# Retiming of the opening unit (bank warm-up, x differences, seeds) and a new PSUM bank layout for the closing tails

A Trainium2 kernel in Tile, reviewed for correctness before it was run.

## The reference

~~~python
import numpy as np
import jax
import jax.numpy as jnp
def _softmax(x, axis=-1):
    return jax.nn.softmax(x, axis=axis)
def _gelu(x):
    return jax.nn.gelu(x, approximate=True)
def _silu(x):
    return jax.nn.silu(x)
def _sigmoid(x):
    return jax.nn.sigmoid(x)
def _layernorm(x, axis=-1, eps=1e-05):
    m = jnp.mean(x, axis=axis, keepdims=True)
    v = jnp.var(x, axis=axis, keepdims=True)
    return (x - m) / jnp.sqrt(v + eps)
def _scatter_add(tgt, idx, src, axis=0):
    return tgt.at[idx].add(src)
def _segment_sum(src, seg, n):
    return jax.ops.segment_sum(src, seg, n)
kernel_name = 'mk_cond_resid_d1_seqx_r4_d36b50'
def setup_inputs(seed: int=0):
    np.random.seed(seed)
    _w = jnp.asarray
    def _rec_inputs():
        import jax
        import jax.numpy as jnp
        _rk = jax.random.key(seed)
        x = -0.0005207 + 1.001 * jax.random.normal(jax.random.fold_in(_rk, 1), (8, 512, 256), jnp.float32)
        _lenS = 512 - jax.random.randint(jax.random.fold_in(_rk, 7), (8,), 0, max(1, 512 // 4) + 1, jnp.int32)
        _lenS2 = 512 - jax.random.randint(jax.random.fold_in(_rk, 8), (8,), 0, max(1, 512 // 4) + 1, jnp.int32)
        fside_Bx8_0 = jax.random.uniform(jax.random.fold_in(_rk, 11), (8, 8), jnp.float32, 0.0, 0.556406)
        condB_sharedgateprob = jax.random.uniform(jax.random.fold_in(_rk, 12), (8,), jnp.float32, 0.0, 0.794948)
        return (x, fside_Bx8_0, condB_sharedgateprob)
    x, fside_Bx8_0, condB_sharedgateprob = _rec_inputs()
    def _L0_cond_setup():
        import jax, jax.numpy as jnp
        import numpy as np
        E, B, S, D, F = (8, 2, 256, 256, 1024)
        key = jax.random.key(seed)
        ks = jax.random.split(key, 9)
        sc_d = 1.0 / np.sqrt(D)
        sc_f = 1.0 / np.sqrt(F)
        hidden_states = jax.random.normal(ks[0], (B, S, D), dtype=jnp.float32)
        gating_probs = jax.nn.softmax(jax.random.normal(ks[1], (B, E), dtype=jnp.float32), axis=-1)
        shared_gate_prob = jax.nn.sigmoid(jax.random.normal(ks[2], (B, 1), dtype=jnp.float32))
        Wg = jax.random.normal(ks[3], (E, D, F), dtype=jnp.float32) * sc_d
        Wu = jax.random.normal(ks[4], (E, D, F), dtype=jnp.float32) * sc_d
        Wd = jax.random.normal(ks[5], (E, F, D), dtype=jnp.float32) * sc_f
        Sg = jax.random.normal(ks[6], (D, F), dtype=jnp.float32) * sc_d
        Su = jax.random.normal(ks[7], (D, F), dtype=jnp.float32) * sc_d
        Sd = jax.random.normal(ks[8], (F, D), dtype=jnp.float32) * sc_f
        return {'hidden_states': hidden_states, 'gating_probs': gating_probs, 'shared_gate_prob': shared_gate_prob, 'Wg': Wg, 'Wu': Wu, 'Wd': Wd, 'Sg': Sg, 'Su': Su, 'Sd': Sd}
    _L0_cond_all = _L0_cond_setup()
    _L0_cond_in = {k: v for k, v in _L0_cond_all.items() if k in ('Wg', 'Wu', 'Wd', 'Sg', 'Su', 'Sd')}
    del _L0_cond_all
    return {'x': x, 'fside_Bx8_0': fside_Bx8_0, 'condB_sharedgateprob': condB_sharedgateprob, 'L0_cond_Wg': _L0_cond_in['Wg'], 'L0_cond_Wu': _L0_cond_in['Wu'], 'L0_cond_Wd': _L0_cond_in['Wd'], 'L0_cond_Sg': _L0_cond_in['Sg'], 'L0_cond_Su': _L0_cond_in['Su'], 'L0_cond_Sd': _L0_cond_in['Sd']}
def reference(x, fside_Bx8_0, condB_sharedgateprob, L0_cond_Wg, L0_cond_Wu, L0_cond_Wd, L0_cond_Sg, L0_cond_Su, L0_cond_Sd):
    import jax
    import jax.numpy as jnp
    def _L0_cond_ref(hidden_states, gating_probs, shared_gate_prob, Wg, Wu, Wd, Sg, Su, Sd):
        import jax, jax.numpy as jnp
        import numpy as np
        E, B, S, D, F = (8, 2, 256, 256, 1024)
        h = hidden_states
        g = jnp.einsum('bsd,edf->ebsf', h, Wg)
        u = jnp.einsum('bsd,edf->ebsf', h, Wu)
        expert_outs = jnp.einsum('ebsf,efd->ebsd', jax.nn.silu(g) * u, Wd)
        expert_output = jnp.einsum('be,ebsd->bsd', gating_probs, expert_outs)
        shared = jnp.einsum('bsf,fd->bsd', jax.nn.silu(h @ Sg) * (h @ Su), Sd)
        sg = shared_gate_prob[:, :, None]
        return (1.0 - sg) * expert_output + sg * shared
    x = x + _L0_cond_ref(x, fside_Bx8_0, condB_sharedgateprob[:, None], L0_cond_Wg, L0_cond_Wu, L0_cond_Wd, L0_cond_Sg, L0_cond_Su, L0_cond_Sd)
    return x
~~~

## The kernel before

This version passed the check below.

~~~python
from contextlib import ExitStack
import concourse.bass as bass
import concourse.tile as tile
from concourse import mybir
from concourse.bass import ts
from concourse.masks import make_identity
from concourse._compat import with_exitstack
F32 = mybir.dt.float32
AF = mybir.ActivationFunctionType
ALU = mybir.AluOpType
PSUM = bass.MemoryType.PSUM
@with_exitstack
def kernel_body(
    ctx: ExitStack,
    tc: tile.TileContext,
    x: bass.AP,
    gates: bass.AP,
    shared_gate: bass.AP,
    Wg: bass.AP,
    Wu: bass.AP,
    Wd: bass.AP,
    Sg: bass.AP,
    Su: bass.AP,
    Sd: bass.AP,
    out: bass.AP,
):
    nc = tc.nc
    B, S, D = x.shape
    E, _, F = Wg.shape
    P = 128
    NT = S // P
    NE = E + 1
    NI = 4
    GRP = F // (NI * P)
    NH = B // NI
    CI = (0.0, 1.0, -1.0, 2.0)
    PAIRS = ((1, 0), (0, 2), (3, 0), (1, 2), (3, 1), (3, 2))
    STARRED = 3
    OWN = (0, 1, 2, 3)
    const = ctx.enter_context(tc.tile_pool(name="const", bufs=1))
    wpool = ctx.enter_context(tc.tile_pool(name="w", bufs=5))
    atpool = ctx.enter_context(tc.tile_pool(name="at", bufs=3))
    upool = ctx.enter_context(tc.tile_pool(name="u", bufs=3))
    xpool = ctx.enter_context(tc.tile_pool(name="xp", bufs=4))
    vpool = ctx.enter_context(tc.tile_pool(name="v", bufs=3))
    bpool = ctx.enter_context(tc.tile_pool(name="b", bufs=2))
    ppool = ctx.enter_context(tc.tile_pool(name="p", bufs=6))
    ddpool = ctx.enter_context(tc.tile_pool(name="dd", bufs=8))
    hpool = ctx.enter_context(tc.tile_pool(name="h", bufs=11))
    sumpool = ctx.enter_context(tc.tile_pool(name="sum", bufs=8))
    tpool = ctx.enter_context(tc.tile_pool(name="t", bufs=2))
    apool = ctx.enter_context(tc.tile_pool(name="ap", bufs=1))
    zpool = ctx.enter_context(tc.tile_pool(name="z", bufs=6))
    spool = ctx.enter_context(tc.tile_pool(name="s", bufs=4))
    dpool = ctx.enter_context(tc.tile_pool(name="d", bufs=2))
    iopool = ctx.enter_context(tc.tile_pool(name="io", bufs=2))
    dram = ctx.enter_context(
        tc.tile_pool(name="dram", bufs=1, space=bass.MemoryType.DRAM)
    )
    ps_g = ctx.enter_context(tc.tile_pool(name="ps_g", bufs=3, space=PSUM))
    ps_o = ctx.enter_context(tc.tile_pool(name="ps_o", bufs=1, space=PSUM))
    ident = const.tile([P, P], F32, name="ident")
    make_identity(nc, ident)
    gp = nc.gpsimd
    ve = nc.vector
    def weights(e):
        return (Wg[e], Wu[e], Wd[e]) if e < E else (Sg, Su, Sd)
    coef = const.tile([P, NE, B], F32, name="coef")
    gt = const.tile([P, B, E], F32, name="gt")
    sgt = const.tile([P, B], F32, name="sgt")
    def load_gates():
        nc.scalar.dma_start(
            gt.rearrange("p b e -> p (b e)"),
            gates.rearrange("b e -> (b e)").partition_broadcast(P),
        )
        nc.scalar.dma_start(sgt, shared_gate.partition_broadcast(P))
    def make_coef():
        rest = const.tile([P, B], F32, name="rest")
        gp.tensor_scalar(rest, sgt, -1.0, 1.0, ALU.mult, ALU.add)
        for e in range(E):
            gp.tensor_tensor(coef[:, e, :], gt[:, :, e], rest, ALU.mult)
        gp.tensor_copy(coef[:, E, :], sgt)
    scratch = {}
    xhub = {}
    xdram = {}
    turned = [False, False]
    po_next = [0]
    held = [False, False]
    def new_po(name, turns=False):
        k = po_next[0]
        if held[k]:
            k = 1 - k
        if not turns:
            po_next[0] = 1 - k
        return ps_o.tile([P, S], F32, tag=f"po{k}", name=name), k
    def turn(bank, blocks):
        for t, block in enumerate(blocks):
            nc.tensor.transpose(bank[:, ts(t, P)], block, ident)
    def load_rows(pool, tag, b):
        rows = []
        for c in range(2):
            if pool is not iopool:
                t = pool.tile([P, 2, D], F32, tag=tag, name=f"xin{b}_{c}")
            elif c == 0:
                both = pool.tile([P, NT, D], F32, tag=tag, name=f"xin{b}")
            if pool is iopool:
                t = both[:, 2 * c : 2 * c + 2]
            nc.sync.dma_start(
                t, x[b].rearrange("(p t) d -> p t d", t=NT)[:, 2 * c : 2 * c + 2, :]
            )
            rows.append(t)
        return rows
    def squares(a, b, q):
        return a[b].rearrange("s (k q d) -> q s k d", k=2, d=32)[q]
    def load_turned(to, b):
        at = x[b].rearrange("(c r t) d -> r t c d", r=32, t=NT)
        for k in (1, 0):
            for q in range(4):
                nc.sync.dma_start(
                    to[k][ts(q, 32)].rearrange("r (t c d) -> r t c d", t=NT, d=32),
                    at[:, :, :, ts(4 * k + q, 32)],
                )
    def first_products(u, rows):
        xt = xhub[0, 0] = xpool.tile([P, 2, S], F32, tag="x", name="x0_0")
        banks = []
        for k in range(2):
            pt, n = new_po(f"ptx0_0_{k}")
            turned[n] = True
            banks.append(pt)
        for m in range(2):
            u.bank[0, 0, m] = new_bank(u, m, "c00")
        def half(t, c):
            return t.rearrange("d (l t h) -> d l t h", l=4, h=32)[:, :, 2 * c : 2 * c + 2]
        def bring(c, k):
            at = banks[k].rearrange("d (l t h) -> d t h l", l=4, h=32)
            for t in range(2):
                nc.tensor.transpose(at[:, 2 * c + t], rows[c][:, t, ts(k, P)], ident)
            (nc.scalar.copy if k else ve.tensor_copy)(half(xt[:, k], c), half(banks[k], c))
        def product(c, m):
            nc.tensor.matmul(
                half(u.bank[0, 0, m], c), u.raw[0][:, m, 0], half(xt[:, 0], c),
                start=c == 0, stop=True, skip_group_check=True,
            )
        bring(0, 0)
        bring(0, 1)
        product(0, 0)
        bring(1, 0)
        product(0, 1)
        bring(1, 1)
        product(1, 0)
        product(1, 1)
    def turn_x(h, rows):
        for i in range(1, NI):
            xt = xpool.tile([P, 2, S], F32, tag="x", name=f"x{h}_{i}")
            for n_, k in enumerate((1, 0)):
                pt, n = new_po(f"ptx{h}_{i}_{k}")
                at = pt.rearrange("d (l t h) -> d t h l", l=4, h=32)
                for t in range(NT):
                    nc.tensor.transpose(at[:, t], rows[i][t // 2][:, t % 2, ts(k, P)], ident)
                turned[n] = True
                if k == 1:
                    nc.scalar.copy(xt[:, 1], pt)
                else:
                    ve.scalar_tensor_tensor(
                        xt[:, 0], xt[:, 1], -CI[i], pt, ALU.mult, ALU.add
                    )
                if n_ == 1:
                    xhub[h, i] = xt
                yield
    def prepare(h):
        def tile_of(name):
            return iopool.tile([P, 2, S], F32, tag="io", name=f"{name}{h}")
        for i in range(NI):
            to = xdram[h, i] = dram.tile([P, 2, S], F32, tag=f"xd{h}_{i}", name=f"xd{h}_{i}")
            rows = [
                zpool.tile([P, S], F32, tag="z", name=f"xin{i}_{k}_{h}") for k in range(2)
            ]
            load_turned(rows, NI * h + i)
            yield
            yield
            both = tile_of(f"xt{i}_")
            for k in (1, 0):
                ve.transpose(both[:, k], rows[k])
                if k == 0 and CI[i] != 0.0:
                    ve.scalar_tensor_tensor(
                        both[:, 0], both[:, 1], -CI[i], both[:, 0], ALU.mult, ALU.add
                    )
                yield
            yield
            for k in (1, 0):
                nc.sync.dma_start(to[:, k], both[:, k])
            yield
        for p, (i, j) in enumerate(PAIRS):
            d = CI[i] - CI[j]
            to = dram.tile([P, 3, S], F32, tag=f"xs{h}_{p}", name=f"xs{h}_{p}")
            at = {}
            for n in (i, j):
                at[n] = tile_of(f"f{p}_{n}_")
                nc.sync.dma_start(at[n], xdram[h, n])
            yield
            yield
            v, B_i, B_j = at[i][:, 0], at[i][:, 1], at[j][:, 1]
            gp.tensor_tensor(v, v, at[j][:, 0], ALU.subtract)
            if d != 1.0:
                gp.tensor_scalar(v, v, 1.0 / d, 0.0, ALU.mult, ALU.add)
            yield
            gp.tensor_tensor(B_j, v, B_j, ALU.add)
            yield
            gp.tensor_tensor(B_i, v, B_i, ALU.add)
            yield
            yield
            yield
            for k, made in enumerate((v, B_j, B_i)):
                nc.sync.dma_start(to[:, k], made)
            scratch[h, p] = to
            yield
    def load_x(h, i):
        xhub[h, i] = xpool.tile([P, 2, S], F32, tag="x", name=f"x{h}_{i}")
        nc.sync.dma_start(xhub[h, i], xdram[h, i])
    def x_difference(u, p):
        i, j = PAIRS[p]
        v = vpool.tile([P, S], F32, tag="v", name=f"v{u.name}_{p}")
        if (u.h, p) not in scratch:
            d = CI[i] - CI[j]
            made = ve.tensor_sub(v, xhub[u.h, i][:, 0], xhub[u.h, j][:, 0])
            if p >= 2:
                tc.keep_in_program_order(made)
            if d != 1.0:
                nc.scalar.mul(v, v, 1.0 / d)
        else:
            nc.sync.dma_start(v, scratch[u.h, p][:, 0])
        u.V[p] = v
    def x_sums(u, p):
        i, j = PAIRS[p]
        v = u.V[p]
        b = bpool.tile([P, 2, S], F32, tag="b", name=f"b{u.name}_{p}")
        if (u.h, p) not in scratch:
            made = ve.tensor_add(b[:, 0], v, xhub[u.h, j][:, 1])
            if p:
                tc.keep_in_program_order(made)
            (gp if p < 5 else ve).tensor_tensor(b[:, 1], v, xhub[u.h, i][:, 1], ALU.add)
            scratch[u.h, p] = dram.tile(
                [P, 3, S], F32, tag=f"xs{u.h}_{p}", name=f"xs{u.h}_{p}"
            )
            u.store.append((scratch[u.h, p], v, b))
        else:
            nc.sync.dma_start(b, scratch[u.h, p][:, 1:3])
        u.VB[p] = b
    def store_forms(u):
        for to, v, b in u.store:
            nc.sync.dma_start(to[:, 0], v)
            nc.sync.dma_start(to[:, 1:3], b)
        u.store = []
    def touch_banks():
        banks = [
            pool.tile([P, S], F32, tag=tag, name=f"touch{tag}{k}")
            for pool, tag, n in ((ps_g, "g0", 3), (ps_g, "g1", 3), (ps_o, "po0", 1), (ps_o, "po1", 1))
            for k in range(n)
        ]
        zero = zpool.tile([P, 2 * S], mybir.dt.bfloat16, tag="z", name="zero")[:, :S]
        ve.memset(zero, 0.0)
        warm = const.tile([P, 1], F32, name="warm")
        nc.scalar.activation(warm, ident[:, 0:1], AF.Silu)
        for bank in banks:
            nc.tensor.matmul(bank, zero[:, 0:P], zero, start=True, stop=True)
    class Unit:
        pass
    units = []
    for h in range(NH):
        for e in range(NE):
            for g in range(GRP):
                u = Unit()
                u.n, u.h, u.e, u.g = len(units), h, e, g
                u.opens = e == 0 and g == 0
                u.closes = e == NE - 1 and g == GRP - 1
                u.name = f"{h}_{e}_{g}"
                u.raw, u.at, u.U, u.W, u.V, u.VB = {}, {}, {}, {}, {}, {}
                u.Ps, u.Ds, u.f, u.bank, u.h_ = {}, {}, {}, {}, {}
                u.sg, u.rows, u.cols, u.X, u.store = {}, {}, {}, {}, []
                u.sums = []
                u.ad, u.Ud, u.Wd = {}, {}, {}
                units.append(u)
    def load_w(u, i, queue=nc.sync):
        if i not in u.raw:
            u.raw[i] = wpool.tile([P, 2, 2, P], F32, tag="w", name=f"w{u.name}_{i}")
        t = u.raw[i]
        for m in range(2):
            queue.dma_start(
                t[:, m],
                weights(u.e)[m][:, ts(NI * u.g + i, P)].rearrange(
                    "(k p) f -> p k f", p=P
                ),
            )
    def doubles(u, i):
        u.at[i] = atpool.tile([P, 2, P], F32, tag="at", name=f"at{u.name}_{i}")
        tc.keep_in_program_order(nc.scalar.mul(u.at[i], u.raw[i][:, :, 0], CI[i]))
        u.a2 = dpool.tile([P, NI, P], F32, tag="a2", name=f"a2{u.name}", bufs=1)
        tc.keep_in_program_order(nc.scalar.mul(u.a2, u.raw_d[:, :, 0:P], 2.0))
    def make_at(u, i):
        raw = u.raw[i]
        if CI[i] == 0.0:
            u.at[i] = raw[:, :, 1]
            return
        if i in u.at:
            gp.tensor_tensor(u.at[i], u.at[i], raw[:, :, 1], ALU.add)
            return
        t = atpool.tile([P, 2, P], F32, tag="at", name=f"at{u.name}_{i}")
        at_of(t, CI[i], raw[:, :, 0], raw[:, :, 1])
        u.at[i] = t
    def at_of(t, c, a, A):
        if c == -1.0:
            gp.tensor_tensor(t, A, a, ALU.subtract)
        else:
            gp.tensor_tensor(t, a, A, ALU.add)
            if c == 2.0:
                gp.tensor_tensor(t, t, a, ALU.add)
    def w_difference(u, p):
        i, j = PAIRS[p]
        U = upool.tile([P, 2, P], F32, tag="u", name=f"u{u.name}_{p}")
        gp.tensor_tensor(U, u.at[i], u.at[j], ALU.subtract)
        u.U[p] = U
    def w_sums(u, p):
        i, j = PAIRS[p]
        d = CI[i] - CI[j]
        W = bpool.tile([P, 2, 2, P], F32, tag="wb", name=f"wb{u.name}_{p}")
        a = [u.raw[k][:, :, 0] for k in (i, j)]
        if d != 1.0:
            for r in range(2):
                nc.scalar.mul(W[:, r], a[r], d)
                a[r] = W[:, r]
        gp.tensor_tensor(W[:, 0], u.U[p], a[0], ALU.subtract)
        gp.tensor_tensor(W[:, 1], a[1], u.U[p], ALU.subtract)
        u.W[p] = W
    def load_d(u):
        t = dpool.tile([P, NI, D], F32, tag="wd", name=f"wd{u.name}")
        r0 = NI * u.g * P
        nc.sync.dma_start(
            t, weights(u.e)[2][r0 : r0 + NI * P].rearrange("(c p) d -> p c d", p=P)
        )
        u.raw_d = t
    def make_ad(u):
        a, A = u.raw_d[:, :, 0:P], u.raw_d[:, :, P : 2 * P]
        t = dpool.tile([P, NI - 1, P], F32, tag="ad", name=f"ad{u.name}")
        if u.n == 0:
            u.a2 = dpool.tile([P, NI, P], F32, tag="a2", name=f"a2{u.name}", bufs=1)
        for i in range(NI):
            u.ad[i] = A[:, i]
            if CI[i] != 0.0:
                u.ad[i] = t[:, i - 1]
                if CI[i] == 2.0 and u.n:
                    gp.tensor_tensor(u.ad[i], u.a2[:, i], A[:, i], ALU.add)
                else:
                    at_of(u.ad[i], CI[i], a[:, i], A[:, i])
        if u.n == 0:
            nc.scalar.mul(u.a2, a, 2.0)
    def d_forms(u, p):
        i, j = PAIRS[p]
        lo, hi = min(i, j), max(i, j)
        U = upool.tile([P, P], F32, tag="ud", name=f"ud{u.name}_{p}", bufs=6)
        gp.tensor_tensor(U, u.ad[i], u.ad[j], ALU.subtract)
        W = upool.tile([P, 2, P], F32, tag="wd", name=f"wd{u.name}_{p}", bufs=6)
        at, d = U.unsqueeze(1).to_broadcast([P, 2, P]), CI[i] - CI[j]
        for c, a in ((2.0, u.a2), (1.0, u.raw_d)):
            if d >= c:
                gp.tensor_tensor(W, at, a[:, lo : hi + 1 : hi - lo, 0:P], ALU.subtract)
                at, d = W, d - c
        u.Ud[p] = U
        u.Wd[p] = {lo: W[:, 0], hi: W[:, 1]}
    def new_bank(u, m, name, spare=False):
        if spare and u.n == 0:
            turned[m] = False
            return ps_o.tile([P, S], F32, tag=f"po{m}", name=f"{name}{m}_{u.name}")
        return ps_g.tile([P, S], F32, tag=f"g{m}", name=f"{name}{m}_{u.name}")
    def finish(u, m, i, j, bank):
        if m == 0:
            s = spool.tile([P, S], F32, tag="sg", name=f"sg{i}{j}_{u.name}")
            nc.scalar.activation(s, bank, AF.Silu)
            u.sg[i, j] = s
        else:
            b = NI * u.h + j
            t = hpool.tile([P, S], F32, tag="h", name=f"h{i}{j}_{u.name}")
            ve.scalar_tensor_tensor(
                t, u.sg[i, j], coef[:, u.e, b : b + 1], bank, ALU.mult, ALU.mult
            )
            u.h_[i, j] = t
    def P_step(u, i, m):
        if (i, i, m) not in u.bank:
            bank = u.bank[i, i, m] = new_bank(u, m, f"c{i}{i}", i == 3)
            nc.tensor.matmul(
                bank, u.raw[i][:, m, 0], xhub[u.h, i][:, 0], start=True, stop=True
            )
        bank = u.bank[i, i, m]
        if i < 3:
            t = ppool.tile([P, S], F32, tag="p", name=f"P{i}{m}_{u.name}")
            nc.scalar.copy(t, bank)
            u.Ps[i, m] = t
        for p, (k, j) in enumerate(PAIRS):
            if max(k, j) == i:
                o = u.Ps[min(k, j), m]
                t = o
                if i < 3:
                    t = zpool.tile([P, S], F32, tag="z", name=f"f{k}{j}{m}_{u.name}")
                if k == i:
                    ve.tensor_sub(t, o, bank)
                else:
                    ve.tensor_sub(t, bank, o)
                u.f[p, m] = t
    def Q_step(u, i, m):
        bank = u.bank[i, i, m]
        nc.tensor.matmul(
            bank, u.at[i][:, m], xhub[u.h, i][:, 1],
            start=False, stop=True, skip_group_check=True,
        )
        t = ddpool.tile([P, S], F32, tag="dd", name=f"D{i}{m}_{u.name}")
        u.Ds[i, m] = t
        if u.n == 0 and m == 1:
            nc.scalar.copy(t, bank)
        finish(u, m, i, i, bank)
        if u.n or m == 0:
            nc.scalar.copy(t, bank)
    def seed(u, p, ms=(0, 1)):
        i, j = PAIRS[p]
        for m in ms:
            u.bank[j, i, m] = new_bank(u, m, f"c{j}{i}")
            nc.scalar.copy(u.bank[j, i, m], u.f[p, m])
    def R1_step(u, p, m):
        i, j = PAIRS[p]
        bank = u.bank[j, i, m]
        nc.tensor.matmul(
            bank, u.U[p][:, m], u.V[p], start=False, stop=True, skip_group_check=True
        )
        other = new_bank(u, m, f"c{i}{j}")
        u.bank[i, j, m] = other
        ve.tensor_sub(other, u.Ds[j, m], bank)
    def R_step(u, p, m, r):
        i, j = PAIRS[p] if r == 0 else PAIRS[p][::-1]
        bank = u.bank[i, j, m]
        nc.tensor.matmul(
            bank, u.W[p][:, r, m], u.VB[p][:, r],
            start=False, stop=True, skip_group_check=True,
        )
        if r == 1:
            ve.tensor_add(bank, bank, u.Ds[j, m])
        finish(u, m, i, j, bank)
    def h_sums(u, p):
        i, j = PAIRS[p]
        if not starred(u, p):
            return
        u.X[p] = tpool.tile([P, S], F32, tag="t", name=f"X{p}_{u.name}")
        ve.tensor_sub(u.X[p], u.h_[j, i], u.h_[i, j])
        for k, l in ((i, j), (j, i)):
            for which, n in (("rows", k), ("cols", l)):
                u.sums.append((which, n, (k, l)))
    def add_sum(u):
        which, n, at = u.sums.pop(0)
        sums = getattr(u, which)
        first = n not in sums
        if first:
            sums[n] = sumpool.tile([P, S], F32, tag="sum", name=f"{which}{n}_{u.name}")
        gp.tensor_tensor(sums[n], u.h_[n, n] if first else sums[n], u.h_[at], ALU.add)
    def flush_sums(u, which, n):
        while any(w == which and k == n for w, k, _ in u.sums):
            add_sum(u)
    def starred(u, p):
        return u.n + 1 < len(units) or p < STARRED
    def closes(u, p):
        return ending(u) and starred(u, p) or u.n + 2 == len(units) and p >= STARRED
    def ending(u):
        return u.closes and u.h + 1 == NH
    kept = {}
    def keep(u, acc, *keys):
        for key in keys:
            if key in acc:
                kept[key] = dram.tile(
                    [P, S], F32, tag=f"kept{key[0]}{key[1]}", name=f"kept{key[0]}{key[1]}"
                )
                nc.sync.dma_start(kept[key], acc[key])
    def down(u, acc):
        opened = u.closes and u.h + 1 < NH
        def tile_of(key):
            acc[key] = apool.tile(
                [P, S], F32, tag=f"acc{key[0]}{key[1]}", name=f"acc{key[0]}{key[1]}_{u.h}"
            )
            return acc[key]
        def put(key, bank, s, pinned=False):
            if key not in acc:
                if s == 1.0:
                    nc.scalar.copy(tile_of(key), bank)
                else:
                    nc.scalar.mul(tile_of(key), bank, s)
            elif s == 1.0:
                ve.tensor_add(acc[key], bank, acc[key])
            elif s == -1.0:
                ve.tensor_sub(acc[key], acc[key], bank)
            else:
                made = ve.scalar_tensor_tensor(
                    acc[key], bank, s, acc[key], ALU.mult, ALU.add
                )
                if pinned:
                    tc.keep_in_program_order(made)
        def seeded(key, w, b):
            po, k = new_po(f"{key[0]}{key[1]}_{u.name}")
            full = key in acc and not turned[k]
            turned[k] = False
            if full:
                nc.scalar.copy(po, acc[key])
            nc.tensor.matmul(
                po, w, b, start=not full, stop=True, skip_group_check=full
            )
            return po, full
        def carried(key, w, b):
            po, full = seeded(key, w, b)
            if full:
                nc.scalar.copy(acc[key], po)
            else:
                put(key, po, 1.0)
            return po if full else acc[key]
        def single(key, w, b):
            po, k = new_po(f"{key[0]}{key[1]}_{u.name}")
            turned[k] = False
            nc.tensor.matmul(po, w, b, start=True, stop=True)
            return po, k
        late = []
        def close_late():
            while late:
                p, i, j, d = late.pop(0)
                V = acc["V", p]
                if d == 1.0:
                    gp.tensor_tensor(acc["b", i], acc["b", i], V, ALU.add)
                    gp.tensor_tensor(acc["b", j], acc["b", j], V, ALU.subtract)
                else:
                    put(("b", i), V, 1.0 / d, True)
                    put(("b", j), V, -1.0 / d, True)
        def pair(p):
            i, j = PAIRS[p]
            d = CI[i] - CI[j]
            A, k = single(("r", p), u.Wd[p][i], u.h_[i, j])
            put(("B", j), A, 1.0)
            held[k] = True
            close_late()
            yield
            args = u.Wd[p][j], u.h_[j, i]
            if p in OWN and not closes(u, p):
                carried(("S", p), *args)
            else:
                if p in OWN:
                    o, full = seeded(("S", p), *args)
                    if not full:
                        ve.tensor_add(o, o, acc["S", p])
                else:
                    o, _ = single(("s", p), *args)
                put(("B", i), o, -1.0)
                put(("V", p), o, -1.0)
            yield
            nc.tensor.matmul(
                A, u.Ud[p], u.X[p], start=False, stop=True, skip_group_check=True
            )
            put(("V", p), A, 1.0)
            if closes(u, p):
                late.append((p, i, j, d))
            held[k] = False
            po_next[0] = 1 - k
            if opened:
                keep(u, acc, ("V", p), ("S", p))
            yield
        if u.n + 1 < len(units):
            order = (0, 1, 2, 3, 4, "p0", "q0", 5, "q1", "p1", "q2", "p2", "q3", "p3")
        else:
            order = (0, 1, 2, "q1", "q2", "p1", "q0", "p2", "p0", "q3", "p3")
        done = {}
        for what in order:
            if isinstance(what, int):
                yield from pair(what)
                continue
            i = int(what[1])
            if what[0] == "p":
                close_late()
            if what[0] == "p":
                flush_sums(u, "rows", i)
                done[what] = carried(("b", i), u.raw_d[:, i, 0:P], u.rows[i])
            else:
                flush_sums(u, "cols", i)
                po, _ = single(("q", i), u.ad[i], u.cols[i])
                put(("B", i), po, 1.0)
                done[what] = po
                close_late()
            if opened:
                keep(u, acc, ("b" if what[0] == "p" else "B", i))
            if ending(u) and f"p{i}" in done and f"q{i}" in done:
                if CI[i] != 0.0:
                    put(("B", i), acc["b", i] if what == order[-1] else done[f"p{i}"], -CI[i])
                for r in (0, 1):
                    ends[u.h, i, r] = acc["bB"[r], i]
            yield
    def turn_back(h, i, r):
        b = NI * h + i
        block = ends.pop((h, i, r))
        pt, n = new_po(f"pto{b}_{r}")
        turned[n] = True
        turn(pt, [block[:, ts(t, P)] for t in range(NT)])
        pt = pt.rearrange("p (t d) -> p t d", t=NT)
        for c, xr in enumerate(last_rows[i]):
            part = xr[:, :, ts(r, P)]
            ve.tensor_add(part, pt[:, 2 * c : 2 * c + 2], part)
    def close_rows(h):
        pin = tc.keep_in_program_order
        def pair_of(name):
            return iopool.tile([P, 2, S], F32, tag="io", name=f"{name}_{h}")
        for i in range(NI):
            y = pair_of(f"y{i}")
            for r in range(2):
                nc.sync.dma_start(y[:, r], kept["bB"[r], i])
            for p, (k, j) in enumerate(PAIRS):
                if i not in (k, j):
                    continue
                s = (1.0 if i == k else -1.0) / (CI[k] - CI[j])
                vs = pair_of(f"vs{i}_{p}")
                nc.sync.dma_start(vs[:, 0], kept["V", p])
                if p in OWN:
                    nc.sync.dma_start(vs[:, 1], kept["S", p])
                yield
                if p in OWN:
                    pin(ve.tensor_sub(vs[:, 0], vs[:, 0], vs[:, 1]))
                    yield
                    if i == k:
                        pin(ve.tensor_sub(y[:, 1], y[:, 1], vs[:, 1]))
                        yield
                pin(
                    ve.scalar_tensor_tensor(
                        y[:, 0], vs[:, 0], s, y[:, 0], ALU.mult, ALU.add
                    )
                )
                yield
            if CI[i] != 0.0:
                pin(
                    ve.scalar_tensor_tensor(
                        y[:, 1], y[:, 0], -CI[i], y[:, 1], ALU.mult, ALU.add
                    )
                )
                yield
            to = pair_of(f"to{i}")
            for r in range(2):
                pin(ve.transpose(to[:, r], y[:, r]))
                yield
            xr = iopool.tile([P, S // 32, 2, 32], F32, tag="io", name=f"xr{h}_{i}")
            for q in range(4):
                nc.sync.dma_start(xr[ts(q, 32)], squares(x, NI * h + i, q))
            yield
            for r in range(2):
                pin(
                    ve.tensor_add(
                        xr[:, :, r], to[:, r].rearrange("p (c d) -> p c d", d=32), xr[:, :, r]
                    )
                )
                yield
            for q in range(4):
                nc.sync.dma_start(squares(out, NI * h + i, q), xr[ts(q, 32)])
    last_rows = {}
    tails = {}
    def tail_banks(j, pools):
        tails[j] = [
            pool.tile([P, 2, D], F32, tag=tag, name=f"tail{j}_{c}")
            for c, (pool, tag) in enumerate(pools)
        ]
    def tail(u, i, j, first):
        for t in range(NT):
            bank = tails[j][t // 2][:, t % 2]
            nc.tensor.matmul(
                bank, u.h_[i, j][:, ts(t, P)], u.raw_d[:, i],
                start=first and t % 2 == 0, stop=True, skip_group_check=True,
            )
    def store_rows(j):
        b = NI * (NH - 1) + j
        for c, xr in enumerate(last_rows[j]):
            for t in (0, 1) if j == NI - 1 and c == 1 else (slice(0, 2),):
                if j in tails:
                    ve.tensor_add(xr[:, t], tails[j][c][:, t], xr[:, t])
                at = out[b].rearrange("(p c t) d -> p c t d", c=2, t=2)[:, c]
                nc.sync.dma_start(at[:, t], xr[:, t])
    HUB_STEPS = [
        (what[0], int(what[1]), int(what[2]))
        for what in "Q00 Q01 P10 P11 P20 P21 Q10 Q11 Q20 Q21 P30 P31 R00 Q30 R01 Q31".split()
    ]
    def gate_up(u, nxt):
        def differences(p):
            x_difference(u, p)
            w_difference(u, p)
        def sums(p):
            x_sums(u, p)
            w_sums(u, p)
        for p, make in ((0, w_difference), (0, w_sums), (1, w_difference), (1, w_sums)):
            make(u, p)
        if u.n:
            make_at(u, 3)
        w_difference(u, 2)
        ahead = ((0, x_difference), (0, x_sums), (1, x_difference), (1, x_sums), (2, x_difference))
        if u.n:
            for p, make in ahead:
                make(u, p)
        step = 0
        for kind, i, m in HUB_STEPS:
            if u.n == 0 and (kind, i) == ("Q", 3):
                continue
            if (kind, i, m) == ("P", 3, 0) and u.n or (kind, i, m) == ("Q", 1, 0) and u.n == 0:
                seed(u, 0)
            if (kind, i, m) == ("P", 3, 0) and u.n == 0:
                seed(u, 1)
            if kind == "Q":
                Q_step(u, i, m)
            elif kind == "P":
                P_step(u, i, m)
                if u.n == 0 and (i, m) == (1, 1):
                    for p, make in ahead[:3]:
                        make(u, p)
            else:
                R1_step(u, 0, m)
            step += 1
            if step == (14 if nxt is None else 8 if u.n == 1 else 2) and u.n:
                make_ad(u)
            if u.n == 1 and step > 10:
                d_forms(u, step - 11)
            if step in (3, 5, 7, 9, 11, 13) and u.n > 1 and nxt is not None:
                d_forms(u, (step - 3) // 2)
            if step == 15 and nxt is None:
                for p in range(STARRED):
                    d_forms(u, p)
            yield
        if u.n == 0:
            make_ad(u)
            for p in range(2):
                d_forms(u, p)
        for p in range(len(PAIRS)):
            last = p + 1 == len(PAIRS)
            if p + 3 < len(PAIRS):
                (differences if u.n else lambda q: w_difference(u, q))(p + 3)
            if nxt is not None:
                if p >= 2:
                    load_w(nxt, p - 2)
                    if p < 5:
                        make_at(nxt, p - 2)
            store_forms(u)
            if p == 5 and nxt is not None:
                load_d(nxt)
            if not last and u.n:
                seed(u, p + 1)
            for m in range(2):
                if not last:
                    R1_step(u, p + 1, m)
                elif nxt is not None:
                    P_step(nxt, 0, m)
                if u.n == 0 and p == 0 and m == 0:
                    yield
                    Q_step(u, 3, 0)
                yield
                for r in range(2):
                    R_step(u, p, m, r)
                    if u.n == 0 and m == 0 and r == 1:
                        if p + 2 < len(PAIRS):
                            x_difference(u, p + 2)
                        if p == 0:
                            yield
                            Q_step(u, 3, 1)
                        for q in {0: (2, 3), 1: (4,), 2: (5,)}.get(p, ()):
                            d_forms(u, q)
                    if u.n == 0 and m == 1 and r == 0:
                        store_forms(u)
                        if not last:
                            x_sums(u, p + 1)
                    if last and m == 1 and r == 1 and nxt is not None:
                        doubles(nxt, 3)
                    if m == 1 and r == 1:
                        h_sums(u, p)
                        if u.n == 0 and p + 2 < len(PAIRS):
                            seed(u, p + 2, (0,))
                            w_sums(u, p + 2)
                            seed(u, p + 2, (1,))
                        elif p + 2 < len(PAIRS):
                            sums(p + 2)
                    yield
    HUB = "GGD" * 8
    BLOCK = "GGDGGDGGD"
    ORDER = HUB + BLOCK * 6
    FIRST = "TGGTGGTGG" + "G" * 16 + BLOCK * 5
    LAST = (
        HUB + BLOCK * 4 + "GDGDGDGDGDGD" + "GDGDBGBXGBBGBBGBB" + "SXXXXXSSS"
    )
    ENDS = [(1, 0), (1, 1), (2, 0), (2, 1), (0, 0), (0, 1), (3, 0), (3, 1)]
    TAILS = [
        (1, 3, ((ps_g, "g0"), (ps_g, "g1"))),
        (1, 2, ((ps_g, "g0"), (ps_g, "g0"))),
        (2, 1, ((ps_g, "g1"), (ps_g, "g1"))),
        (3, 1, None),
        (3, 2, None),
        (2, 3, None),
    ]
    STORES = [0, 1, 2, 3]
    TAKE = 22
    ends = {}
    AHEAD_AT = (8, 11, 14, 17, 20)
    CLOSE_AT = (3, 9, 15, 21, 27)
    HAND = {mybir.EngineType.PE, mybir.EngineType.Pool}
    by_hand = ExitStack()
    by_hand.enter_context(
        tc.manual_schedule(engines=HAND | {mybir.EngineType.Activation})
    )
    load_w(units[0], 0, nc.scalar)
    load_gates()
    touch_banks()
    loaded = []
    for i in range(NI):
        loaded.append(load_rows(hpool, "h", i))
        if i:
            load_w(units[0], i)
    turning = turn_x(0, loaded)
    first_products(units[0], loaded[0])
    for m in range(2):
        P_step(units[0], 0, m)
    load_d(units[0])
    make_coef()
    for i in range(NI):
        make_at(units[0], i)
    behind, acc, ahead, closing = iter(()), {}, prepare(1), close_rows(0)
    for u in units:
        final = u.closes
        nxt = units[u.n + 1] if u.n + 1 < len(units) else None
        g = gate_up(u, nxt)
        nG = nD = 0
        for what in FIRST if u.n == 0 else LAST if nxt is None else ORDER:
            if what == "G":
                if nG == TAKE:
                    for _ in behind:
                        pass
                    if u.opens:
                        acc = {}
                    behind = down(u, acc)
                if final and nxt is not None and nG in (18, 21, 24, 27):
                    load_x(u.h + 1, (nG - 18) // 3)
                if nxt is None and nG == 40:
                    for i in range(NI):
                        last_rows[i] = load_rows(
                            *((zpool, "z") if i in (1, 2) else (iopool, "io")), NI * u.h + i
                        )
                if nG > (TAKE if u.n else TAKE + 6) and nG % 2 == 0 or nxt is None:
                    for _ in range(2 if nxt is None else 1):
                        if u.sums:
                            add_sum(u)
                for _ in range(2 if u.n and units[u.n - 1].opens or nxt is None else 1):
                    if nG < TAKE and u.n and units[u.n - 1].sums:
                        add_sum(units[u.n - 1])
                next(g)
                nG += 1
                closes_here = u.h and u.n % (NE * GRP) >= 2 and nxt is not None
                if closes_here and nG - len(HUB_STEPS) in CLOSE_AT:
                    next(closing, None)
            elif what == "T":
                for _ in range(2):
                    next(turning, None)
            elif what == "B":
                turn_back(u.h, *ENDS.pop(0))
            elif what == "X":
                i, j, pools = TAILS.pop(0)
                if pools:
                    tail_banks(j, pools)
                tail(u, i, j, bool(pools))
            elif what == "S":
                store_rows(STORES.pop(0))
            else:
                next(behind, None)
                nD += 1
                if u.n >= 2 and nD in AHEAD_AT:
                    next(ahead, None)
        for _ in g:
            pass
        if u.closes:
            for _ in ahead:
                pass
        if u.n + 2 == len(units):
            for _ in closing:
                pass
        if u.n == 0:
            by_hand.close()
            by_hand.enter_context(tc.manual_schedule(engines=HAND))
        for _ in turning:
            pass
    by_hand.close()
_INS = [
    "x",
    "fside_Bx8_0",
    "condB_sharedgateprob",
    "L0_cond_Wg",
    "L0_cond_Wu",
    "L0_cond_Wd",
    "L0_cond_Sg",
    "L0_cond_Su",
    "L0_cond_Sd",
]
_OUTS = [((8, 512, 256), "float32")]
def kernel(**inputs):
    import numpy as _np
    import concourse.bacc as _bacc
    import concourse.tile as _tile
    from concourse import mybir as _mybir
    from concourse.bass_utils import run_bass_kernel_spmd as _run
    nc = _bacc.Bacc("TRN2", target_bir_lowering=False, num_devices=1)
    arrays, args = {}, []
    for name in _INS:
        a = _np.ascontiguousarray(inputs[name])
        arrays[f"in_{name}_dram"] = a
        args.append(nc.dram_tensor(f"in_{name}_dram", a.shape, _mybir.dt.from_np(a.dtype), kind="ExternalInput").ap())
    for i, (shape, dtype) in enumerate(_OUTS):
        dt = _mybir.dt.from_np(_np.dtype(dtype))
        args.append(nc.dram_tensor(f"out_{i}_dram", shape, dt, kind="ExternalOutput").ap())
    with _tile.TileContext(nc) as tc:
        kernel_body(tc, *args)
    r = _run(nc, [arrays], core_ids=[0])
    got = tuple(r.results[0][f"out_{i}_dram"] for i in range(len(_OUTS)))
    return got[0]
~~~

## The change

The change shortens both ends of the kernel. At the start, the warm-up writes seven PSUM banks from a smaller zero tile read with a broadcast. Unit 0 makes one of its x differences and some of its seeds earlier, and its R1 steps interleave with the last P steps.
At the end, the last 128-row block of output 3 gets its own PSUM bank, so its neighbour can be added and stored while the last matmul still runs. Half of output 1's tail moves to `po1` to make room. Rows of outputs 0 and 3 are loaded and added as whole tiles.

~~~diff
--- before.py
+++ after.py
@@ -98,14 +98,9 @@
             nc.tensor.transpose(bank[:, ts(t, P)], block, ident)
     def load_rows(pool, tag, b):
         rows = []
         for c in range(2):
-            if pool is not iopool:
-                t = pool.tile([P, 2, D], F32, tag=tag, name=f"xin{b}_{c}")
-            elif c == 0:
-                both = pool.tile([P, NT, D], F32, tag=tag, name=f"xin{b}")
-            if pool is iopool:
-                t = both[:, 2 * c : 2 * c + 2]
+            t = pool.tile([P, 2, D], F32, tag=tag, name=f"xin{b}_{c}")
             nc.sync.dma_start(
                 t, x[b].rearrange("(p t) d -> p t d", t=NT)[:, 2 * c : 2 * c + 2, :]
             )
             rows.append(t)
@@ -224,13 +219,17 @@
             d = CI[i] - CI[j]
             made = ve.tensor_sub(v, xhub[u.h, i][:, 0], xhub[u.h, j][:, 0])
             if p >= 2:
                 tc.keep_in_program_order(made)
-            if d != 1.0:
+            elif d != 1.0:
                 nc.scalar.mul(v, v, 1.0 / d)
         else:
             nc.sync.dma_start(v, scratch[u.h, p][:, 0])
         u.V[p] = v
+    def x_scaled(u, p):
+        i, j = PAIRS[p]
+        if CI[i] - CI[j] != 1.0:
+            nc.scalar.mul(u.V[p], u.V[p], 1.0 / (CI[i] - CI[j]))
     def x_sums(u, p):
         i, j = PAIRS[p]
         v = u.V[p]
         b = bpool.tile([P, 2, S], F32, tag="b", name=f"b{u.name}_{p}")
@@ -256,14 +255,17 @@
             pool.tile([P, S], F32, tag=tag, name=f"touch{tag}{k}")
             for pool, tag, n in ((ps_g, "g0", 3), (ps_g, "g1", 3), (ps_o, "po0", 1), (ps_o, "po1", 1))
             for k in range(n)
         ]
-        zero = zpool.tile([P, 2 * S], mybir.dt.bfloat16, tag="z", name="zero")[:, :S]
+        zero = zpool.tile([P, 2 * S], mybir.dt.bfloat16, tag="z", name="zero")[:, :P]
         ve.memset(zero, 0.0)
         warm = const.tile([P, 1], F32, name="warm")
         nc.scalar.activation(warm, ident[:, 0:1], AF.Silu)
-        for bank in banks:
-            nc.tensor.matmul(bank, zero[:, 0:P], zero, start=True, stop=True)
+        for bank in banks[:-1]:
+            nc.tensor.matmul(
+                bank.rearrange("p (n c) -> p n c", c=P), zero,
+                zero.unsqueeze(1).to_broadcast([P, S // P, P]), start=True, stop=True,
+            )
     class Unit:
         pass
     units = []
     for h in range(NH):
@@ -598,8 +600,12 @@
         pt, n = new_po(f"pto{b}_{r}")
         turned[n] = True
         turn(pt, [block[:, ts(t, P)] for t in range(NT)])
         pt = pt.rearrange("p (t d) -> p t d", t=NT)
+        if i in whole_rows:
+            part = whole_rows[i][:, :, ts(r, P)]
+            ve.tensor_add(part, pt, part)
+            return
         for c, xr in enumerate(last_rows[i]):
             part = xr[:, :, ts(r, P)]
             ve.tensor_add(part, pt[:, 2 * c : 2 * c + 2], part)
     def close_rows(h):
@@ -654,34 +660,40 @@
                 )
                 yield
             for q in range(4):
                 nc.sync.dma_start(squares(out, NI * h + i, q), xr[ts(q, 32)])
-    last_rows = {}
+    last_rows, whole_rows = {}, {}
     tails = {}
     def tail_banks(j, pools):
         tails[j] = [
             pool.tile([P, 2, D], F32, tag=tag, name=f"tail{j}_{c}")
             for c, (pool, tag) in enumerate(pools)
         ]
+    def tail_part(j, t):
+        if t == 3 and len(tails[j]) == 3:
+            return tails[j][2][:, 0], True
+        return tails[j][t // 2][:, t % 2], t % 2 == 0
     def tail(u, i, j, first):
         for t in range(NT):
-            bank = tails[j][t // 2][:, t % 2]
+            bank, opens = tail_part(j, t)
             nc.tensor.matmul(
                 bank, u.h_[i, j][:, ts(t, P)], u.raw_d[:, i],
-                start=first and t % 2 == 0, stop=True, skip_group_check=True,
+                start=first and opens, stop=True, skip_group_check=True,
             )
     def store_rows(j):
         b = NI * (NH - 1) + j
         for c, xr in enumerate(last_rows[j]):
             for t in (0, 1) if j == NI - 1 and c == 1 else (slice(0, 2),):
                 if j in tails:
-                    ve.tensor_add(xr[:, t], tails[j][c][:, t], xr[:, t])
+                    part = tails[j][c][:, t] if isinstance(t, slice) else tail_part(j, 2 * c + t)[0]
+                    ve.tensor_add(xr[:, t], part, xr[:, t])
                 at = out[b].rearrange("(p c t) d -> p c t d", c=2, t=2)[:, c]
                 nc.sync.dma_start(at[:, t], xr[:, t])
     HUB_STEPS = [
         (what[0], int(what[1]), int(what[2]))
         for what in "Q00 Q01 P10 P11 P20 P21 Q10 Q11 Q20 Q21 P30 P31 R00 Q30 R01 Q31".split()
     ]
+    OPENING_STEPS = HUB_STEPS[:10] + [("P", 3, 0), ("R", 0, 0), ("P", 3, 1), ("R", 0, 1)]
     def gate_up(u, nxt):
         def differences(p):
             x_difference(u, p)
             w_difference(u, p)
@@ -697,11 +709,9 @@
         if u.n:
             for p, make in ahead:
                 make(u, p)
         step = 0
-        for kind, i, m in HUB_STEPS:
-            if u.n == 0 and (kind, i) == ("Q", 3):
-                continue
+        for kind, i, m in HUB_STEPS if u.n else OPENING_STEPS:
             if (kind, i, m) == ("P", 3, 0) and u.n or (kind, i, m) == ("Q", 1, 0) and u.n == 0:
                 seed(u, 0)
             if (kind, i, m) == ("P", 3, 0) and u.n == 0:
                 seed(u, 1)
@@ -742,8 +752,10 @@
             if p == 5 and nxt is not None:
                 load_d(nxt)
             if not last and u.n:
                 seed(u, p + 1)
+            if u.n == 0 and p == 0:
+                x_difference(u, 2)
             for m in range(2):
                 if not last:
                     R1_step(u, p + 1, m)
                 elif nxt is not None:
@@ -755,24 +767,27 @@
                 for r in range(2):
                     R_step(u, p, m, r)
                     if u.n == 0 and m == 0 and r == 1:
                         if p + 2 < len(PAIRS):
-                            x_difference(u, p + 2)
+                            seed(u, p + 2, (0,))
+                            if p:
+                                x_difference(u, p + 2)
+                            x_scaled(u, p + 2)
                         if p == 0:
+                            x_sums(u, 1)
                             yield
                             Q_step(u, 3, 1)
                         for q in {0: (2, 3), 1: (4,), 2: (5,)}.get(p, ()):
                             d_forms(u, q)
                     if u.n == 0 and m == 1 and r == 0:
                         store_forms(u)
-                        if not last:
+                        if 0 < p < len(PAIRS) - 1:
                             x_sums(u, p + 1)
                     if last and m == 1 and r == 1 and nxt is not None:
                         doubles(nxt, 3)
                     if m == 1 and r == 1:
                         h_sums(u, p)
                         if u.n == 0 and p + 2 < len(PAIRS):
-                            seed(u, p + 2, (0,))
                             w_sums(u, p + 2)
                             seed(u, p + 2, (1,))
                         elif p + 2 < len(PAIRS):
                             sums(p + 2)
@@ -785,11 +800,11 @@
         HUB + BLOCK * 4 + "GDGDGDGDGDGD" + "GDGDBGBXGBBGBBGBB" + "SXXXXXSSS"
     )
     ENDS = [(1, 0), (1, 1), (2, 0), (2, 1), (0, 0), (0, 1), (3, 0), (3, 1)]
     TAILS = [
-        (1, 3, ((ps_g, "g0"), (ps_g, "g1"))),
+        (1, 3, ((ps_g, "g0"), (ps_g, "g1"), (ps_g, "g1"))),
         (1, 2, ((ps_g, "g0"), (ps_g, "g0"))),
-        (2, 1, ((ps_g, "g1"), (ps_g, "g1"))),
+        (2, 1, ((ps_g, "g1"), (ps_o, "po1"))),
         (3, 1, None),
         (3, 2, None),
         (2, 3, None),
     ]
@@ -836,11 +851,16 @@
                 if final and nxt is not None and nG in (18, 21, 24, 27):
                     load_x(u.h + 1, (nG - 18) // 3)
                 if nxt is None and nG == 40:
                     for i in range(NI):
-                        last_rows[i] = load_rows(
-                            *((zpool, "z") if i in (1, 2) else (iopool, "io")), NI * u.h + i
-                        )
+                        b = NI * u.h + i
+                        if i in (1, 2):
+                            last_rows[i] = load_rows(zpool, "z", b)
+                            continue
+                        both = iopool.tile([P, NT, D], F32, tag="io", name=f"xin{b}")
+                        nc.sync.dma_start(both, x[b].rearrange("(p t) d -> p t d", t=NT))
+                        whole_rows[i] = both
+                        last_rows[i] = [both[:, 0:2], both[:, 2:4]]
                 if nG > (TAKE if u.n else TAKE + 6) and nG % 2 == 0 or nxt is None:
                     for _ in range(2 if nxt is None else 1):
                         if u.sums:
                             add_sum(u)
~~~

## The check

The check is the build for the chip, then a run in the instruction-level simulator with its race detector on. The run must end, and the outputs must be finite and agree with the reference within bounds. The ways it can end:

A. it passes
B. a data race: two accesses to the same memory (SBUF, PSUM or DRAM) that nothing orders, a PSUM bank conflict among them
C. a semaphore race: a wait that different increments can meet, or an increment or clear that is not ordered with a wait and can change what the wait sees
D. deadlock or hang: instructions wait on each other for ever, whether the build finds the cycle, the simulator stops, or the run times out
E. NaN or inf turns up in an output or on the way
F. wrong values: finite, but they differ from the reference by more than the check allows
G. a read of memory that was never written or still holds another tile's data, or an access out of bounds
H. the build refuses the kernel: no space, an operand or instruction that the hardware rules do not allow, or a check of the builder such as low-precision accumulation
I. the chip stops the program with an error

## The review, before the run

**Least trusted: g1 slots at the first `X` of `LAST`.** `ps_g` has `bufs=3`, so tag `g1` has three slots. `TAILS[0]` is now `(1, 3, ((ps_g, "g0"), (ps_g, "g1"), (ps_g, "g1")))`, so the first `X` needs two g1 tiles where it needed one.

Position of that `X`:
- The last unit's `gate_up` yields 16 hub steps and then 6 per pair, so p=4 is G41..46 and p=5 is G47..52.
- `HUB + BLOCK * 4 + "GD"*6` uses 46 G. The rest is `G47 D G48 D B G49 B X G50 B B G51 B B G52 B B`.
- G48 and G49 are `R_step(5, 0, 0)` and `R_step(5, 0, 1)`. G51 and G52 are `R_step(5, 1, 0)` and `R_step(5, 1, 1)`.

g1 tiles live at that `X`:
- `bank[2,3,1]` was seeded at the start of p=4. Its last use is the matmul, add and finish of G52.
- `bank[3,2,1]` is `other` from `R1_step(5, 1)` at G44. Its last use is G51.
- One slot is therefore free, once p=4's banks are finished.

`tail(u, 1, 3, True)` issues t=0 and t=1 into g0, which is free because all m=0 R steps are already issued. The t=2 matmul goes into `tails[3][1]` and takes the third g1 slot. The t=3 matmul goes through `tail_part` into `tails[3][2]`, a fourth g1 tile.

A slot opens only when G51 or G52 has run its matmul and its bank has been read. Those matmuls come later on PE, and PE is in `HAND` under `tc.manual_schedule(engines=HAND)` until the final `by_hand.close()`. PE cannot pass the t=3 matmul, and that matmul waits for PE work behind it.

The old layout needed 2 live + 1 = 3 at this point; the new one needs 2 + 2 = 4. Moving `tails[1][1]` to `po1` keeps the final g1 total at three, but that saving comes only at the third `X`, after G52.

The middle of a unit also wants four tiles per tag (pair p, seed p+1, `other` p+1). There the fourth is first written by `ve.tensor_sub(other, ...)` on Vector, which is not hand-ordered. PE goes on to `R_step(p, ...)` and frees a slot. The tail's fourth tile is first written by PE itself, so that escape is missing.

**Unit 0, checked.**
- Seeds: `seed(u, p + 2, (0,))` follows `R_step(p, 0, 1)`. g0 then holds two banks of p+1 plus the seed. Pair p's banks are released by Silu reads that precede the seed on Activation. No cycle.
- V: `x_difference(u, 2)` takes the third of three `v` slots. `xhub[0, 3]` exists after the third `T`.
- Scaling: d is 1, 1, 2, 2, 1, 3. Pairs 0 and 1 need none; `x_scaled` covers 2, 3 and 5 before their `x_sums` and R1.
- `x_sums(u, 1)` takes the second of two `b` slots. Pairs 2 to 5 still get their sums through `0 < p < 5`. Each form is stored once.
- `OPENING_STEPS` has 14 entries and the later steps yield 38; `FIRST` has 52 G.

**Warm-up.** The matmul output `[P, 4, P]` matches the broadcast moving operand: 512 fp32, one bank. `po1` is no longer touched, but unit 0's `P_step` for i=3 opens it with a full `start=True` matmul and clears `turned[1]` before any seeded accumulation there. The untouched `po1` tile has no accessor, a small build risk.

**Tail flags and indices.** t=0, t=2 and t=3 open separate banks for j=3. t=1 writes columns whose bits t=0 cleared, so it overwrites, as the Trainium skill's page "PSUM — Partial Sum Buffer" describes. `store_rows(3)` reads `tail_part(3, 2)` and `tail_part(3, 3)`, the same places the matmuls wrote. `tails[1]` on `po1` comes after all `turn_back` calls.

**Rows.** `whole_rows` and `last_rows` view the same tile, and the single DMA has the same row mapping. Safe.

Chances: A 9%, B 1%, C 0.5%, D 84%, E 0.5%, F 1.5%, G 1%, H 2%, I 0.5%.

Forecast: D.

## The result

The version deadlocked.

~~~text
DeadlockException: Deadlock detected!
Tile tail3_2_17416 (needed by I-17420, InstMatmult from kernel.py::678) is waiting for a slot of tag 'g1' of pool 'ps_g' (bufs=3); all of that tag's slots are held by c231_1_8_1_17338, c321_1_8_1_17364, tail3_1_17415.
If the tiles on a line above must be live at the same time, raise bufs= for their tag or give some of them another tag.
  line 933, in kernel: with _tile.TileContext(nc) as tc:
~~~

## The repair

A later version passed the same check. Against the failing version:

~~~diff
--- before.py
+++ after.py
@@ -253,14 +253,14 @@
     def touch_banks():
         banks = [
             pool.tile([P, S], F32, tag=tag, name=f"touch{tag}{k}")
-            for pool, tag, n in ((ps_g, "g0", 3), (ps_g, "g1", 3), (ps_o, "po0", 1), (ps_o, "po1", 1))
+            for pool, tag, n in ((ps_g, "g0", 3), (ps_g, "g1", 3), (ps_o, "po0", 1))
             for k in range(n)
         ]
         zero = zpool.tile([P, 2 * S], mybir.dt.bfloat16, tag="z", name="zero")[:, :P]
         ve.memset(zero, 0.0)
         warm = const.tile([P, 1], F32, name="warm")
         nc.scalar.activation(warm, ident[:, 0:1], AF.Silu)
-        for bank in banks[:-1]:
+        for bank in banks:
             nc.tensor.matmul(
                 bank.rearrange("p (n c) -> p n c", c=P), zero,
                 zero.unsqueeze(1).to_broadcast([P, S // P, P]), start=True, stop=True,
@@ -801,9 +801,9 @@
     )
     ENDS = [(1, 0), (1, 1), (2, 0), (2, 1), (0, 0), (0, 1), (3, 0), (3, 1)]
     TAILS = [
-        (1, 3, ((ps_g, "g0"), (ps_g, "g1"), (ps_g, "g1"))),
-        (1, 2, ((ps_g, "g0"), (ps_g, "g0"))),
-        (2, 1, ((ps_g, "g1"), (ps_o, "po1"))),
+        (1, 3, ((ps_g, "g0"), (ps_g, "g1"), (ps_g, "g0"))),
+        (1, 2, ((ps_g, "g0"), (ps_o, "po1"))),
+        (2, 1, ((ps_g, "g1"), (ps_g, "g1"))),
         (3, 1, None),
         (3, 2, None),
         (2, 3, None),
~~~

## Which parts matter

Each of these was run through the same check:

- only the part of the repair at lines 256 to 256 (from `for pool, tag, n in ((ps_g, "g0", 3), (ps_g, "g1", 3), (ps_o, "po0", 1`) of the failing version: deadlocked, as before
- only the part of the repair at lines 263 to 263 (from `for bank in banks[:-1]:`) of the failing version: deadlocked, as before
- only the part of the repair at lines 804 to 806 (from `(1, 3, ((ps_g, "g0"), (ps_g, "g1"), (ps_g, "g1"))),`) of the failing version: passed the check

## Why

**The fault.** The first entry of `TAILS` in the failing version, `(1, 3, ((ps_g, "g0"), (ps_g, "g1"), (ps_g, "g1"))),`, asks for two `g1` tiles where the old entry asked for one. Tag `g1` of `ps_g` has `bufs=3`, and two of its slots are still occupied at that place.

**Where that place is.** In the last unit each `G` of `LAST` is one `next(g)`. `HUB` gives 16, `BLOCK * 4` gives 24, and the `GD` run gives 6, which makes 46. In `"GDGDBGBXGBBGBBGBB"` the first `X` then stands between G49 and G50. `gate_up` yields 16 hub steps and six steps per pair:
- p=4 covers G41 to G46. `seed(u, 5)` runs in G41 and `R1_step(u, 5, 1)` in G44.
- p=5 covers G47 to G52. The m=0 matmuls of `R_step` are in G48 and G49. The m=1 matmuls are in G51 and G52.

**The count on `g1` at the first `X`.**
- `c231_1_8_1` is `u.bank[2, 3, 1]`. It is first written by the seed and last used in G52.
- `c321_1_8_1` is `u.bank[3, 2, 1]`. It is first written by `ve.tensor_sub(other, u.Ds[j, m], bank)` in G44 and last used in G51.
- `tail3_1` is first written by the t=2 matmul of this `X`.
- `tail3_2` is first written by the t=3 matmul of this `X`. That is four tiles on three slots.

**The cycle.** In code order the waiter is the t=3 matmul. All three holders took their slots before it, but each still has PE work after it. The two banks await their `R_step` matmuls in G51 and G52. `tail3_1` awaits `tail(u, 2, 3, False)` of the last `X`, and then `store_rows(3)`. PE is in `HAND` under `tc.manual_schedule(engines=HAND)`, so it keeps code order. The t=3 matmul therefore waits for slots that cannot be freed before later PE instructions have run. The message names exactly this waiter and these three holders.

The old table needed 2 + 1 = 3 slots here. Raising `bufs`, as the message suggests, has no room: 3 + 3 + 1 + 1 one-bank slots already use all eight banks.

**The repair.** Lines 804 to 806 alone passed, so they are the cure. `tail3_2` moves to `g0`. The `g0` banks of pair 5 had their last matmuls in G48 and G49, ahead of the `X`, so Activation and Vector can finish reading them without later PE work.

By counting, the other two lines are needed as well, though line 804 alone was not run:
- With `tail3_0` and `tail3_2` on `g0`, the old `(ps_g, "g0"), (ps_g, "g0")` for output 2 would make four long-lived tiles, so one goes to `po1`.
- `po1` has one buffer, so output 1 must leave it and returns to `g1` twice. G52 has by then been issued, and `g1` holds `tail3_1`, `tail1_0` and `tail1_1`.

This removes the cycle and keeps the separate bank for the last block of output 3.

**What has nothing to do with it.** The edits at lines 256 and 263 of `touch_banks`, each run alone, deadlocked as before. The tails edit passed with the unused `po1` tile still in the list, so these two are tidying. The changes to unit 0 and to the whole-row loads passed unaltered.

**Not settled.** The message does not list the instructions that would release each holder. Those come from the code, as does the reading of `manual_schedule` as fixed program order.

## On a chip

No program reaches the chip, because the exception is raised when `with _tile.TileContext(nc) as tc:` closes. By the code's order, a stream built this way would leave TensorE waiting on its own later matmuls, which would be a hang; nothing shown tests that.

## The review in hindsight

The review named both the cause and the letter. The deciding step was to place the first `X` between G49 and G50, list the `g1` banks still owed a matmul, and reach "the new one needs 2 + 2 = 4" against three slots. The message names the same waiter and holders. The contrast with the mid-unit fourth tile also mattered: that tile is first written by Vector, so an over-full tag there does not stop PE, while the tail's is first written by PE.

The warm-up paragraph leaves out earlier uses of `po1`. "unit 0's `P_step` for i=3 opens it" holds for the first seeded accumulation there, but does not mention `first_products`, which takes `po1` through `new_po` and writes it with transposes earlier. This does not touch the forecast.

The "small build risk" of the untouched tile is answered by the run of lines 804 to 806 alone, which passed with that tile left in.

## What to carry to other kernels

When a tile is added to a tag or moved to another, count that tag's live tiles at the place of the new tile's first write, not only at the end of the phase. When that first write is on an engine held to program order, a holder that still has an instruction on the same engine after it cannot free its slot in time. Check that enough holders of the chosen tag have already had their last instruction issued on that engine, and that their remaining readers do not wait for later work there. Then recount every tag that the swap touches.
